# A change to a kernel

A Trainium2 kernel in Tile for eight cores. Each change is traced through the code before it is run; then its result is given, and at the end why.

## The inputs

From the reference program:

~~~python
kernel_name = 'mk_cond_seq_d1_seqx_r2_18eb6f'
_drawn_inputs = setup_float32
def setup_float32(seed: int=0):
    np.random.seed(seed)
    _w = jnp.asarray
    def _rec_inputs():
        import jax
        import jax.numpy as jnp
        _rk = jax.random.key(0)
        x = -0.0003929 + 0.9999 * jax.random.normal(jax.random.fold_in(_rk, 1), (8, 512, 512), jnp.float32)
        _lenS = 512 - jax.random.randint(jax.random.fold_in(_rk, 7), (8,), 0, max(1, 512 // 4) + 1, jnp.int32)
        _lenS2 = 512 - jax.random.randint(jax.random.fold_in(_rk, 8), (8,), 0, max(1, 512 // 4) + 1, jnp.int32)
        cond_256 = -0.0209273 + 1.04763 * jax.random.normal(jax.random.fold_in(_rk, 11), (8, 128), jnp.float32)
        return (x, cond_256)
    x, cond_256 = _rec_inputs()
    def _L0_cond_setup():
        import jax, jax.numpy as jnp
        import numpy as np
        EPS = 1e-06
        def act_quant(x):
            scale = 127.0 / jnp.clip(jnp.max(jnp.abs(x), axis=-1, keepdims=True), 1e-05, None)
            return jnp.clip(jnp.round(x * scale), -128.0, 127.0) / scale
        def weight_quant(w):
            scale = 1.0 / jnp.clip(jnp.mean(jnp.abs(w)), 1e-05, None)
            return jnp.clip(jnp.round(w * scale), -1.0, 1.0) / scale
        key = jax.random.key(0)
        k0, k1, k2, k3, k4 = jax.random.split(key, 5)
        B, S, D, FF, C = (4, 2048, 512, 2048, 128)
        return {'x': jax.random.normal(k0, (B, S, D), jnp.float32), 'cond': jax.random.normal(k1, (B, C), jnp.float32), 'norm_w': jax.random.normal(k2, (D, C), jnp.float32) * 0.02, 'up_w': jax.random.normal(k3, (2 * FF, D), jnp.float32) * 0.02, 'down_w': jax.random.normal(k4, (D, FF), jnp.float32) * 0.02}
    _L0_cond_all = _L0_cond_setup()
    _L0_cond_in = {k: v for k, v in _L0_cond_all.items() if k in ('norm_w', 'up_w', 'down_w')}
    del _L0_cond_all
    return {'x': x, 'cond_256': cond_256, 'L0_cond_norm_w': _L0_cond_in['norm_w'], 'L0_cond_up_w': _L0_cond_in['up_w'], 'L0_cond_down_w': _L0_cond_in['down_w']}
def setup_float32(seed=0):
    import zlib
    import numpy as np
    out = dict(_drawn_inputs(seed))
    spreads = {}
    factors = {}
    for name, (base, spread) in spreads.items():
        noise = np.random.default_rng([zlib.crc32(name.encode()), seed]).standard_normal(out[name].shape)
        drawn = base * np.exp(spread * noise) if base else spread * noise
        out[name] = jnp.asarray(drawn.astype(out[name].dtype))
    for name, factor in factors.items():
        out[name] = (out[name] * factor).astype(out[name].dtype)
    return out
def setup_inputs():
    return {k: jnp.asarray(v).astype(jnp.bfloat16) for k, v in setup_float32(0).items()}
~~~

## The kernel

This version passes the check below.

~~~python
from concourse import bass, mybir
from concourse.libnrt import ArmIdentity, get_dma_mask_from_physical
from concourse.masks import make_identity
ACT = mybir.ActivationFunctionType
OP = mybir.AluOpType
AX = mybir.AxisListType
ENG = mybir.EngineType
BF16 = mybir.dt.bfloat16
FP16 = mybir.dt.float16
FP32 = mybir.dt.float32
I16 = mybir.dt.int16
ALL = ("core_a", "core_b", "hbm")
P = 128
NT = 4
KT = 4
MAGIC = 1536.0
ARMS = 512
def chip_of(arm):
    first = int(arm) - int(arm) % 8
    return [ArmIdentity(first + i, n=ARMS) for i in range(8)]
def root_of(arm):
    (root,) = [core for core in chip_of(arm) if core.logical % 8 == 0]
    return root
def engine_mask(arm, root):
    return get_dma_mask_from_physical(int(arm) % 128, int(root) % 128)
def arrivals(root):
    return sum(engine_mask(core, root).bit_count() for core in chip_of(root) if core != root)
def input_shard_spec():
    return {
        "x": (ALL, None, None),
        "cond_256": (ALL, None),
        "L0_cond_up_w": (ALL, None),
        "L0_cond_down_w": (None, ALL),
    }
def kernel(tc, ins, outs):
    nc = tc.nc
    x, cond = ins["x"], ins["cond_256"]
    nw, up, down = ins["L0_cond_norm_w"], ins["L0_cond_up_w"], ins["L0_cond_down_w"]
    out = outs[0]
    groups = [list(range(8))]
    engines = {ENG.PE, ENG.DVE, ENG.Activation, ENG.Pool, ENG.SP}
    with (
        tc.sbuf_pool(name="const", bufs=1) as cp,
        tc.sbuf_pool(name="work", bufs=3) as wp,
        tc.psum_pool(name="ps", bufs=2) as pp,
    ):
        up0a = cp.tile([P, 8, 2, 128], BF16, name="up0a")
        up0b = cp.tile([P, 8, 2, 128], BF16, name="up0b")
        upT = [None] + [cp.tile([P, 8, KT, 128], BF16, name=f"upT{i}") for i in range(1, 4)]
        dnT = [cp.tile([P, 8, 4, 256], FP16, name=f"dnT{i}") for i in range(2)]
        stat = cp.tile([P, 8], FP32, name="stat")
        pieces = [(0, 0), (1, 256), (0, 256), (1, 0), (2, 0), (2, 256), (3, 0), (3, 256)]
        parts = [[(0, 256)]] * 6 + [[(0, 128), (128, 128)], [(0, 128), (128, 64), (192, 64)]]
        yg = [cp.tile([P, 8, 256], BF16, name=f"yg{i}") for i in range(len(pieces))]
        with (
            tc.collective(
                replica_groups=groups,
                shared_outs=[t[:] for t in (up0a, up0b, *upT[1:], *dnT, stat, *yg)],
                sems=7 + len(pieces),
            ) as cc,
            tc.manual_schedule(engines=engines),
        ):
            s_up, s_up0b = cc.sems[0:4], cc.sems[4]
            s_stat, s_dn, s_y = cc.sems[5], cc.sems[6], cc.sems[7:]
            ys = [cp.tile([P, 256], BF16, name=f"y{i}") for i in range(len(pieces))]
            def bcast(dst, src, sem):
                inc = cc.remote_dma_broadcast_einops(
                    dst, src, remote_sem=sem, repeat="R p f -> S p R f"
                )
                trig = cc.last_trigger
                cc.wait_inc(sem, inc, acquire=[dst])
                return trig
            x_sb = cp.tile([P, NT, 512], BF16, name="x_sb")
            up_sb = cp.tile([P, 4, 512], BF16, name="up_sb")
            dn_sb = cp.tile([P, 4, 256], BF16, name="dn_sb")
            nw_sb = cp.tile([P, KT, 128], BF16, name="nw_sb")
            cond_sb = cp.tile([P, 128], BF16, name="cond_sb")
            upr = up[:, :].rearrange("(f p) d -> p f d", p=P)
            xr = x[0].rearrange("(g p) d -> p g d", p=P)
            nc.sync.dma_start(out=up_sb[:, 0:1], in_=upr[:, 0:1])
            nc.scalar.dma_start(out=x_sb[:, 0:1], in_=xr[:, 0:1])
            nc.sync.dma_start(out=cond_sb[:], in_=cond[0:1, :].to_broadcast([P, 128]))
            nc.scalar.dma_start(out=nw_sb[:], in_=nw[:, :].rearrange("(p k) c -> p k c", k=KT))
            nc.sync.dma_start(out=x_sb[:, 1:2], in_=xr[:, 1:2])
            nc.sync.dma_start(out=up_sb[:, 1:2], in_=upr[:, 1:2])
            nc.sync.dma_start(out=up_sb[:, 2:3], in_=upr[:, 2:3])
            warm = cp.tile([P, 512], BF16, name="warm")
            nc.vector.memset(warm[:], 0.5)
            ident = cp.tile([P, P], BF16, name="ident")
            make_identity(nc, ident[:])
            ident_h = cp.tile([P, P], FP16, name="ident_h")
            nc.vector.tensor_copy(ident_h[:], ident[:])
            ident_f = cp.tile([P, P], FP32, name="ident_f")
            nc.vector.tensor_copy(ident_f[:], ident[:])
            ones = cp.tile([P, P], FP32, name="ones")
            nc.vector.memset(ones[:], 1.0)
            def warmup(n):
                wt = pp.tile([P, 512], FP32, name="po")
                for i in range(n):
                    nc.tensor.matmul(wt[:], warm[:, 0:128], warm[:], start=True, stop=True)
            eps = cp.tile([P, 1], FP32, name="eps")
            nc.vector.memset(eps[:], 1e-6)
            pre = cp.tile([P, 1], FP32, name="pre")
            nc.scalar.activation(pre[:], eps[:], ACT.Sqrt)
            upk = up_sb[:].rearrange("p f (c k) -> p f k c", k=KT)
            mine = [cp.tile([P, KT, 128], BF16, name=f"mineU{f}") for f in range(4)]
            tps = [None] * 4
            def up_transpose(f, name="tp"):
                tps[f] = pp.tile([P, KT, 128], BF16, name=name)
                for k in range(KT):
                    nc.tensor.transpose(tps[f][:, k], upk[:, f, k], ident[:])
            def up_send(f, eng, sem, k0=0, k1=KT, dst=None):
                op = nc.scalar.copy if eng is nc.scalar else nc.vector.tensor_copy
                ev = op(mine[f][:, k0:k1], tps[f][:, k0:k1])
                dst = upT[f] if dst is None else dst
                bcast(
                    dst[:].rearrange("p r k c -> p r (k c)"),
                    mine[f][:, k0:k1].rearrange("p k c -> p (k c)"),
                    sem,
                )
                return ev
            def after(dma, ev):
                tc.add_manual_dep(
                    dma.ins, ev.ins.name,
                    mybir.DependencyInfo(mybir.DependencyClass.Sync, mybir.DependencyReason.DATA),
                    reason="leave the DMA engines to the weight broadcasts",
                )
            ss = cp.tile([P, NT], FP32, name="ss")
            rstd = cp.tile([P, NT], FP32, name="rstd")
            cs = cp.tile([P, KT], FP32, name="cs")
            hT = cp.tile([P, KT, NT, 128], BF16, name="hT")
            def ssq(g):
                sq = wp.tile([P, 512], BF16, name="sq")
                nc.scalar.activation(sq[:], x_sb[:, g], ACT.Square, accum_out=ss[:, g:g + 1])
            minus = cp.tile([P, 1], FP32, name="minus")
            nc.vector.memset(minus[:], -MAGIC)
            neg_half = cp.tile([P, 2], FP32, name="neg_half")
            nc.vector.memset(neg_half[:], -0.5)
            rms = cp.tile([P, NT], FP32, name="rms")
            xns = [None] * NT
            def rstd_act(g):
                sl = slice(g, g + 1)
                nc.scalar.activation(rms[:, sl], ss[:, sl], ACT.Sqrt, bias=eps[:], scale=1.0 / 512)
                nc.vector.reciprocal(rstd[:, sl], rms[:, sl])
            def rstd_pool(sl):
                nc.vector.tensor_scalar(rms[:, sl], ss[:, sl], 1.0 / 512, 1e-6, OP.mult, OP.add)
                nc.gpsimd.tensor_tensor(rstd[:, sl], rms[:, sl], neg_half[:], OP.pow)
            def xnorm(g):
                xns[g] = wp.tile([P, 512], BF16, name="xn")
                nc.vector.tensor_scalar(xns[g][:], x_sb[:, g], rstd[:, g:g + 1], None, OP.mult)
            def col_scale(k):
                junk = wp.tile([P, 128], FP32, name="junk")
                nc.vector.tensor_tensor_reduce(
                    out=junk[:], in0=nw_sb[:, k], in1=cond_sb[:], op0=OP.mult, op1=OP.add,
                    scale=1.0, scalar=1.0, accum_out=cs[:, k:k + 1],
                )
            xts = [None] * NT
            def x_transpose(g):
                xts[g] = pp.tile([P, KT, 128], BF16, name="tp")
                xk = xns[g][:].rearrange("p (c k) -> p k c", k=KT)
                for k in range(KT):
                    nc.tensor.transpose(xts[g][:, k], xk[:, k], ident[:])
            def x_evac(g, k0=0, k1=KT):
                nc.vector.tensor_tensor(
                    hT[:, k0:k1, g], xts[g][:, k0:k1],
                    cs[:, k0:k1].unsqueeze(2).to_broadcast([P, k1 - k0, 128]), OP.mult
                )
            def x_evac_act(g):
                for k in range(KT):
                    nc.scalar.mul(hT[:, k, g], xts[g][:, k], cs[:, k:k + 1])
            warmup(4)
            up_transpose(0)
            up_send(0, nc.vector, s_up[0], 0, 2, up0a)
            up_send(0, nc.vector, s_up0b, 2, 4, up0b)
            ssq(0)
            warmup(3)
            col_scale(0)
            col_scale(1)
            rstd_act(0)
            xnorm(0)
            col_scale(2)
            col_scale(3)
            x_transpose(0)
            x_evac(0, 0, 2)
            x_evac(0, 2, 4)
            ssq(1)
            rstd_act(1)
            xnorm(1)
            up_transpose(1)
            ev1 = up_send(1, nc.scalar, s_up[1])
            up_transpose(2, "po")
            nc.scalar.activation(pre[:], eps[:], ACT.Gelu)
            after(nc.sync.dma_start(out=up_sb[:, 3:4], in_=upr[:, 3:4]), ev1)
            asum = cp.tile([P, 1], FP32, name="asum")
            junk2 = cp.tile([P, 1024], BF16, name="junk2")
            def dn_abs():
                nc.scalar.activation(
                    junk2[:], dn_sb[:].rearrange("p f c -> p (f c)"), ACT.Abs, accum_out=asum[:]
                )
                bcast(stat[:].rearrange("p (r f) -> p r f", f=1), asum[:], s_stat)
            mean = cp.tile([P, 1], FP32, name="mean")
            dq = cp.tile([P, 1024], FP16, name="dq")
            mineB = cp.tile([P, 4, 256], FP16, name="mineB")
            mineT = cp.tile([P, 4, 256], FP16, name="mineT")
            tot1 = cp.tile([P, 1], FP32, name="tot1")
            wsc = cp.tile([P, 1], FP32, name="wsc")
            pms = []
            def dn_total():
                nc.vector.tensor_reduce(out=tot1[:], in_=stat[:], axis=AX.X, op=OP.add)
            def dn_mean():
                pms.append(pp.tile([P, 1], FP32, name="tp"))
                nc.tensor.matmul(pms[0][:], ones[:], tot1[:], start=True, stop=True)
            def dn_scale():
                nc.vector.tensor_scalar(mean[:], pms[0][:], 1.0 / (512 * 2048), 1e-5, OP.mult, OP.max)
                nc.vector.reciprocal(wsc[:], mean[:])
            def dn_quant():
                nc.vector.tensor_scalar(
                    dq[:], dn_sb[:].rearrange("p f c -> p (f c)"), wsc[:], MAGIC, OP.mult, OP.add
                )
                nc.vector.tensor_scalar(dq[:], dq[:], MAGIC + 1, MAGIC - 1, OP.min, OP.max)
            pts = []
            def dn_transpose():
                pts.append(pp.tile([P, 2, 4, 128], FP16, name="tp"))
                for f in range(2):
                    for d in range(4):
                        nc.tensor.transpose(
                            pts[0][:, f, d], dq[:, d * 256 + f * 128: d * 256 + f * 128 + 128], ident_h[:]
                        )
            def dn_send():
                B11, B12, B21, B22 = (mineB[:, i] for i in range(4))
                T1, T2, T3, T4 = (mineT[:, i] for i in range(4))
                for f in range(2):
                    nc.scalar.activation(
                        mineB[:, 2 * f:2 * f + 2].rearrange("p b c -> p (b c)"),
                        pts[0][:, f].rearrange("p k c -> p (k c)"), ACT.Identity, bias=minus[:],
                    )
                inc = cc.remote_dma_broadcast_einops(
                    dnT[0][:].rearrange("p r b c -> p r (b c)"), mineB[:].rearrange("p b c -> p (b c)"),
                    remote_sem=s_dn, repeat="R p f -> S p R f",
                )
                nc.gpsimd.tensor_tensor(T1, B12, B11, OP.subtract)
                nc.gpsimd.tensor_tensor(T2, B22, T1, OP.subtract)
                nc.gpsimd.tensor_tensor(T3, B22, B12, OP.subtract)
                nc.gpsimd.tensor_tensor(T4, B21, T2, OP.subtract)
                inc += cc.remote_dma_broadcast_einops(
                    dnT[1][:].rearrange("p r b c -> p r (b c)"), mineT[:].rearrange("p b c -> p (b c)"),
                    remote_sem=s_dn, repeat="R p f -> S p R f",
                )
                cc.wait_inc(s_dn, inc, acquire=[t[:] for t in dnT])
            hbuf = [cp.tile([P, 16, 128], BF16, name=f"h{g}") for g in range(NT)]
            qbuf = hbuf
            amax = [cp.tile([P, 512], BF16, name=f"amax{g}") for g in range(NT)]
            def wup(j, r, k):
                if j:
                    return upT[j][:, r, k]
                return up0a[:, r, k] if k < 2 else up0b[:, r, k - 2]
            def up_half(g, j, r0, t, k0=0, k1=KT):
                for r in range(4):
                    for k in range(k0, k1):
                        nc.tensor.matmul(
                            t[:, r], wup(j, r0 + r, k), hT[:, k, g],
                            start=(r == 0 and k == 0), stop=(r == 3 and k == KT - 1),
                        )
            abt = {}
            def gate(g, j, gp):
                ge = wp.tile([P, 512], FP32, name="ge")
                nc.scalar.activation(ge[:], gp[:].rearrange("p r c -> p (r c)"), ACT.Gelu)
                return ge
            def mult(g, j, ge, vp):
                hq = hbuf[g][:].rearrange("p (r f) c -> p r f c", f=4)[:, :, j]
                nc.vector.tensor_tensor(
                    hq, vp[:], ge[:].rearrange("p (r c) -> p r c", r=4), OP.mult
                )
            def absmax(g, j):
                hq = hbuf[g][:].rearrange("p (r f) c -> p r f c", f=4)[:, :, j]
                am = amax[g]
                ab = am if j == 0 else wp.tile([P, 512], BF16, name="ab")
                nc.vector.tensor_scalar(
                    ab[:].rearrange("p (r c) -> p r c", r=4).bitcast(I16),
                    hq.bitcast(I16), 0x7FFF, None, OP.bitwise_and,
                )
                if j:
                    nc.vector.tensor_tensor(am[:], am[:], ab[:], OP.max)
            def up_tiles():
                return [pp.tile([P, 4, 128], FP32, name=n) for n in ("gp", "vp")]
            def up_quad(g, j, pe=(), pre=(), post=(), act=()):
                gp, vp = up_tiles()
                up_half(g, j, 4, gp)
                for f in pe:
                    f()
                ge = gate(g, j, gp)
                for f in act:
                    f()
                up_half(g, j, 0, vp)
                for f in pre:
                    f()
                mult(g, j, ge, vp)
                for f in post:
                    f()
                absmax(g, j)
            def up_first():
                t0, t1 = up_tiles(), up_tiles()
                up_half(0, 0, 4, t0[0], 0, 2)
                up_half(0, 0, 0, t0[1], 0, 2)
                x_transpose(1)
                x_evac(1)
                up_half(0, 0, 4, t0[0], 2, 4)
                ge0 = gate(0, 0, t0[0])
                up_half(0, 0, 0, t0[1], 2, 4)
                mult(0, 0, ge0, t0[1])
                absmax(0, 0)
                ev2 = up_send(2, nc.scalar, s_up[2])
                after(nc.sync.dma_start(out=x_sb[:, 2:4], in_=xr[:, 2:4]), ev2)
                nc.sync.dma_start(out=dn_sb[:], in_=down[:, :].rearrange("(f p) d -> p f d", p=P))
                up_half(1, 0, 4, t1[0])
                ge1 = gate(1, 0, t1[0])
                up_half(1, 0, 0, t1[1])
                mult(1, 0, ge1, t1[1])
                absmax(1, 0)
            cdeq = [cp.tile([P, 1], FP32, name=f"cdeq{g}") for g in range(NT)]
            scol = [cp.tile([P, 1], FP32, name=f"scol{g}") for g in range(NT)]
            sbc = [cp.tile([P, 128], FP32, name=f"sbc{g}") for g in range(NT)]
            a1s = [cp.tile([P, 128], BF16, name=f"a1_{g}") for g in range(NT)]
            def fold(g):
                am = amax[g]
                nc.vector.tensor_tensor(am[:, 0:256], am[:, 0:256], am[:, 256:512], OP.max)
                nc.vector.tensor_tensor(a1s[g][:], am[:, 0:128], am[:, 128:256], OP.max)
            cts = [None] * NT
            def col_transpose(g):
                cts[g] = pp.tile([P, 128], BF16, name="tp")
                nc.tensor.transpose(cts[g][:], a1s[g][:], ident[:])
            def col(g):
                a2 = wp.tile([P, 1], FP32, name="a2")
                nc.vector.tensor_reduce(out=a2[:], in_=cts[g][:], axis=AX.X, op=OP.max)
                a3 = wp.tile([P, 1], FP32, name="a3")
                nc.vector.tensor_scalar(a3[:], a2[:], 1e-5, 1.0 / 127.0, OP.max, OP.mult)
                nc.vector.reciprocal(scol[g][:], a3[:])
                nc.vector.tensor_scalar(cdeq[g][:], a3[:], mean[:], None, OP.mult)
            def scale_bc(g):
                t = pp.tile([P, 128], FP32, name="tp")
                nc.tensor.transpose(t[:], scol[g][:].to_broadcast([P, 128]), ident_f[:])
                nc.scalar.copy(sbc[g][:], t[:])
            qis = [cp.tile([P, 16, 128], I16, name=f"qi{g}") for g in range(NT)]
            def quant(g, j, eng=nc.vector):
                eng.tensor_tensor(
                    qis[g][:, 4 * j:4 * j + 4], hbuf[g][:, 4 * j:4 * j + 4],
                    sbc[g][:].unsqueeze(1).to_broadcast([P, 4, 128]), OP.mult,
                )
            def conv(g, j):
                b = slice(4 * j + (g == 1), 4 * j + 4, 1 + (g == 1))
                nc.scalar.copy(qbuf[g][:, b], qis[g][:, b])
            Ss = [cp.tile([P, 8, 128], FP16, name=f"S{i}") for i in range(1, 5)]
            S = {(a, i): Ss[i - 1] for a in (0,) for i in range(1, 5)}
            def mix(a, i, eng=nc.vector):
                A11, A12 = qis[a][:, 0::2], qis[a][:, 1::2]
                A21, A22 = qis[a + 1][:, 0::2], qis[a + 1][:, 1::2]
                x0, x1, op = {
                    1: (A21, A22, OP.add),
                    2: (S[a, 1][:], A11, OP.subtract),
                    3: (A11, A21, OP.subtract),
                    4: (qbuf[a][:, 1::2], S[a, 2][:], OP.subtract),
                }[i]
                eng.tensor_tensor(S[a, i][:], x0, x1, op)
            banks = {}
            bank_of = {1: "po", 6: "po", 7: "po", 4: "po", 2: "gp", 5: "vp", 3: "vp"}
            def product(a, i, c0=0, c1=256, bank=None):
                bank = bank_of[i] if bank is None else bank
                key = a, bank, c0 if i == 2 else 0
                first = i in (1, 2, 5)
                if key not in banks:
                    banks[key] = pp.tile([P, 512], FP32, name=bank)
                left = {
                    1: qbuf[a][:, 0::2], 2: qbuf[a][:, 1::2], 4: qbuf[a + 1][:, 1::2],
                    3: S[a, 4][:], 5: S[a, 1][:], 6: S[a, 2][:], 7: S[a, 3][:],
                }[i]
                right = {
                    1: dnT[0][:, :, 0], 2: dnT[0][:, :, 2], 3: dnT[0][:, :, 3],
                    5: dnT[1][:, :, 0], 6: dnT[1][:, :, 1], 7: dnT[1][:, :, 2], 4: dnT[1][:, :, 3],
                }[i]
                for r in range(8):
                    nc.tensor.matmul(
                        banks[key][:, c0:c1], left[:, r], right[:, r, c0:c1],
                        start=(first and r == 0), stop=(r == 7), skip_group_check=(not first),
                    )
            yt = {(a, i): cp.tile([P, 256], FP32, name=f"yt{i}_{a}") for a in (0,) for i in (11, 12, 22)}
            piece_of = {(a, c): n for n, (a, c) in enumerate(pieces)}
            def combine(a, i, c0=0, c1=256, bank=None):
                b = a + 1
                ca, cb = cdeq[a][:], cdeq[b][:]
                lo, hi = slice(0, 256), slice(256, 512)
                def y(g, c):
                    return ys[piece_of[g, c]][:]
                dst, scale, add = {
                    1: (yt[a, 11][:], ca, x_sb[:, a, lo]),
                    2: (y(a, 0), ca, yt[a, 11][:]),
                    6: (yt[a, 12][:], ca, x_sb[:, a, hi]),
                    5: (yt[a, 22][:], cb, x_sb[:, b, hi]),
                    7: (y(b, 256), cb, yt[a, 22][:]),
                    3: (y(a, 256), ca, yt[a, 12][:]),
                    4: (y(b, 0), cb, x_sb[:, b, lo]),
                }[i]
                cols = slice(c0, c1)
                key = a, bank_of[i] if bank is None else bank, c0 if i == 2 else 0
                nc.vector.scalar_tensor_tensor(
                    dst[:, cols], banks[key][:, cols], scale, add[:, cols], OP.mult, OP.add
                )
            pos = {}
            def down_mm(g, ids, c0, w=256, name="po"):
                if (g, c0) not in pos:
                    pos[g, c0] = (pp.tile([P, 512], FP32, name=name), [])
                po, done = pos[g, c0]
                h, off = c0 // 256, c0 % 256
                for i in ids:
                    nc.tensor.matmul(
                        po[:, 0:w], qbuf[g][:, i], dnT[0][:, i // 2, 2 * (i % 2) + h, off:off + w],
                        start=(not done), stop=(len(done) == 15),
                    )
                    done.append(i)
            def finish(n, part=0):
                g, c0 = pieces[n]
                p0, pw = parts[n][part]
                nc.vector.scalar_tensor_tensor(
                    ys[n][:, p0:p0 + pw], pos[g, c0 + p0][0][:, 0:pw], cdeq[g][:],
                    x_sb[:, g, c0 + p0:c0 + p0 + pw], OP.mult, OP.add
                )
            def collect():
                for arm in tc.SwitchCoreId([ENG.Pool, ENG.SP], n=ARMS):
                    rank = arm.logical % 8
                    root = root_of(arm)
                    for n, (g, c0) in enumerate(pieces):
                        for p0, pw in parts[n]:
                            cols = slice(p0, p0 + pw)
                            if rank:
                                cc.remote_dma(
                                    yg[n][:, rank, cols], ys[n][:, cols], remote_sem=s_y[n],
                                    pid=root.pa.pnc, routing_id=root.pa.rid,
                                    dma_engine_mask=engine_mask(arm, root),
                                )
                        if rank == 0:
                            cc.wait_inc(s_y[n], len(parts[n]) * arrivals(root), acquire=[yg[n][:]])
                            rows = out[:, g * 128:(g + 1) * 128, c0:c0 + 256].rearrange("r p d -> p r d")
                            nc.sync.dma_start(out=rows[:, 0], in_=ys[n][:])
                            nc.sync.dma_start(out=rows[:, 1:8], in_=yg[n][:, 1:8])
            def do(f, *a):
                return lambda: f(*a)
            up_first()
            up_quad(0, 1, pe=[do(up_transpose, 3)], act=[do(up_send, 3, nc.scalar, s_up[3])])
            up_quad(1, 1)
            ssq(2)
            ssq(3)
            rstd_pool(slice(2, 4))
            up_quad(0, 2, act=[dn_abs], post=[do(xnorm, 2)])
            up_quad(1, 2, post=[dn_total])
            xnorm(3)
            up_quad(0, 3, post=[do(x_transpose, 2), do(x_evac, 2)])
            up_quad(1, 3, pe=[dn_mean], act=[dn_scale, do(fold, 0)], post=[dn_quant])
            fold(1)
            up_quad(2, 0, pe=[do(col_transpose, 0)])
            dn_transpose()
            dn_send()
            col(0)
            up_quad(2, 1)
            col_transpose(1)
            col(1)
            scale_bc(0)
            for j in range(4):
                quant(0, j, nc.gpsimd)
            up_quad(2, 2, pe=[do(x_transpose, 3)], act=[do(x_evac_act, 3)])
            scale_bc(1)
            quant(1, 0)
            quant(1, 1, nc.gpsimd)
            quant(1, 2, nc.gpsimd)
            up_quad(2, 3)
            fold(2)
            up_quad(3, 0, act=[do(conv, 0, 0)])
            up_quad(3, 1, pe=[do(col_transpose, 2)], act=[do(conv, 0, 1)], pre=[do(col, 2), do(quant, 1, 3)])
            scale_bc(2)
            for j in range(4):
                quant(2, j, nc.gpsimd)
            mix(0, 1)
            mix(0, 2)
            up_quad(3, 2, act=[do(conv, 0, 2), do(conv, 0, 3)])
            mix(0, 3)
            mix(0, 4, nc.gpsimd)
            up_quad(3, 3)
            fold(3)
            product(0, 1)
            combine(0, 1)
            product(0, 2)
            mix(0, 3)
            col_transpose(3)
            col(3)
            combine(0, 2)
            product(0, 6)
            scale_bc(3)
            for j in range(4):
                conv(1, j)
            combine(0, 6)
            quant(3, 0)
            product(0, 5)
            combine(0, 5)
            quant(3, 1)
            product(0, 7)
            combine(0, 7)
            quant(3, 2)
            product(0, 3)
            combine(0, 3)
            quant(3, 3)
            for j in range(4):
                conv(2, j)
            for j in range(4):
                conv(3, j)
            product(0, 4)
            combine(0, 4)
            for n in range(4, 8):
                g, c0 = pieces[n]
                for i, (p0, pw) in enumerate(parts[n]):
                    down_mm(g, range(16), c0 + p0, pw, ("gp", "vp")[i % 2])
                    finish(n, i)
            collect()
~~~

## The check

Each version is built for the chip and then run in the instruction-level simulator with its race detector on. The run must end, and the outputs must be finite and agree with the reference within bounds. A version can fail by a data race, a semaphore race, a deadlock, NaN or inf, wrong values, a read of memory that it has not written, or a refusal by the build. The simulator fills memory that was never written with NaN and refuses most reads of bytes that still belong to an earlier tile. Tile gives a tile its slot at its first write; tiles of one tag take their slots in the order in which the code first writes them, while other ready work may be reordered; a deadlock over slots is found when the kernel is built.

## Change 1, to the kernel above

~~~diff
--- before.py
+++ after.py
@@ -271,19 +271,23 @@
                 nc.vector.tensor_tensor(
                     hq, vp[:], ge[:].rearrange("p (r c) -> p r c", r=4), OP.mult
                 )
-            def absmax(g, j):
+            def absval(g, j):
                 hq = hbuf[g][:].rearrange("p (r f) c -> p r f c", f=4)[:, :, j]
-                am = amax[g]
-                ab = am if j == 0 else wp.tile([P, 512], BF16, name="ab")
+                ab = wp.tile([P, 512], BF16, name="ab") if j else amax[g]
                 nc.vector.tensor_scalar(
                     ab[:].rearrange("p (r c) -> p r c", r=4).bitcast(I16),
                     hq.bitcast(I16), 0x7FFF, None, OP.bitwise_and,
                 )
+                return ab
+            def absmax(g, j, between=()):
+                ab = absval(g, j)
+                for f in between:
+                    f()
                 if j:
-                    nc.vector.tensor_tensor(am[:], am[:], ab[:], OP.max)
+                    nc.vector.tensor_tensor(amax[g][:], amax[g][:], ab[:], OP.max)
             def up_tiles():
                 return [pp.tile([P, 4, 128], FP32, name=n) for n in ("gp", "vp")]
-            def up_quad(g, j, pe=(), pre=(), post=(), act=()):
+            def up_quad(g, j, pe=(), pre=(), post=(), act=(), between=()):
                 gp, vp = up_tiles()
                 up_half(g, j, 4, gp)
                 for f in pe:
@@ -297,7 +301,7 @@
                 mult(g, j, ge, vp)
                 for f in post:
                     f()
-                absmax(g, j)
+                absmax(g, j, between)
             def up_first():
                 t0, t1 = up_tiles(), up_tiles()
                 up_half(0, 0, 4, t0[0], 0, 2)
@@ -480,38 +484,35 @@
             mix(0, 1)
             mix(0, 2)
             up_quad(3, 2, act=[do(conv, 0, 2), do(conv, 0, 3)])
+            mix(0, 4, nc.gpsimd)
+            up_quad(3, 3, post=[do(product, 0, 1)], between=[do(combine, 0, 1)])
             mix(0, 3)
-            mix(0, 4, nc.gpsimd)
-            up_quad(3, 3)
             fold(3)
-            product(0, 1)
-            combine(0, 1)
             product(0, 2)
-            mix(0, 3)
-            col_transpose(3)
-            col(3)
+            for j in range(4):
+                conv(1, j)
             combine(0, 2)
             product(0, 6)
-            scale_bc(3)
-            for j in range(4):
-                conv(1, j)
+            col_transpose(3)
             combine(0, 6)
-            quant(3, 0)
+            col(3)
             product(0, 5)
             combine(0, 5)
+            product(0, 7)
+            scale_bc(3)
+            combine(0, 7)
+            quant(3, 0)
             quant(3, 1)
-            product(0, 7)
-            combine(0, 7)
-            quant(3, 2)
             product(0, 3)
             combine(0, 3)
+            quant(3, 2)
+            for j in range(4):
+                conv(2, j)
+            product(0, 4)
+            combine(0, 4)
             quant(3, 3)
             for j in range(4):
-                conv(2, j)
-            for j in range(4):
                 conv(3, j)
-            product(0, 4)
-            combine(0, 4)
             for n in range(4, 8):
                 g, c0 = pieces[n]
                 for i, (p0, pw) in enumerate(parts[n]):
~~~

### Trace

1. Hunks in order.
 - `absmax` is split: `absval(g, j)` writes `ab` (tag `ab`, or `amax[g]` for j = 0), then `between` callbacks run, then the max into `amax[g]`.
 - `up_quad` gains `between` and hands it to `absmax`.
 - `mix(0, 4, nc.gpsimd)` now precedes `up_quad(3, 3)`, while `mix(0, 3)` is issued once, after it. Previously `mix(0, 3)` was issued twice.
 - `product(0, 1)` becomes a `post` of `up_quad(3, 3)` (PSUM tag `po`), and `combine(0, 1)` a `between`.
 - The tail is reordered: conv of groups 1 and 2, `col_transpose(3)`, `col(3)`, `scale_bc(3)`, the quants of group 3, products 7, 3, 4 and their combines. No semaphore, shape or tile size changes.

2. Does the split keep the maximum right? For j = 0, `ab` is `amax[g]`; `absval` writes it and the `if j` skips the max. For j = 1..3, a fresh `ab` is written, then `nc.vector.tensor_tensor(amax[g][:], amax[g][:], ab[:], OP.max)`. The calls in `up_first`, `absmax(0, 0)` and `absmax(1, 0)`, use the default empty `between`. The tile still carries `name="ab"`, 3 slots of 1 KiB, one allocation per call with j > 0. While `combine(0, 1)` runs between write and read, no other `ab` is allocated. The values match the old code.

3. Has S4 its inputs when `mix(0, 4)` moves ahead of `mix(0, 3)`? The table entry is `4: (qbuf[a][:, 1::2], S[a, 2][:], OP.subtract)`. S2 comes from `mix(0, 2)`, issued just before `up_quad(3, 2)`. The odd blocks of `qbuf[0]`, namely 1, 3, ..., 15, come from `conv(0, 0)` to `conv(0, 3)`; the last two sit in the `act` list of `up_quad(3, 2)`. S3 is not an operand. On Pool the neighbours before it are `quant(2, j)`, which write `qis[2]`, so nothing it reads was written by the preceding Pool work. All operands are SBUF, legal for GpSimd. The dictionary also forms `S[a, 1][:]`, which is only a view. The inputs are written earlier under the same names.

4. Does one issue of `mix(0, 3)` suffice? It reads `qis[0][:, 0::2]` and `qis[1][:, 0::2]`. The last writer of `qis[1]` is `quant(1, 3)` in the `pre` of `up_quad(3, 1)`; `qis[0]` was finished by the four gpsimd quants before `up_quad(2, 2)`. Nothing later writes either. Its only consumer is `7: S[a, 3][:]`, and `product(0, 7)` comes after. The dropped issue wrote identical bytes, so no reader loses its producer.

5. Can `product(0, 1)` run inside `up_quad(3, 3)`? `left` is `qbuf[0][:, 0::2]`, blocks 0 to 14, finished by the convs of step 3. `right` is `dnT[0][:, :, 0]`, acquired by `cc.wait_inc(s_dn, inc, acquire=[t[:] for t in dnT])` in `dn_send`, issued before `up_quad(2, 1)`. Its tile is tag `po`; the four tags gp, vp, po, tp with two slots of one bank each make 8 banks, unchanged. The earlier `po` tiles are the two warmups and `up_transpose(2, "po")`; their last uses are long issued. At r = 0 `start` is true, and r = 1..7 accumulate in columns 0:256. The bank differs from the quad's gp and vp, so the flag clears nothing live there: the Trainium skill (PSUM page) gives a first matmul's clearing as its own 2 KiB bank.

6. Could `combine(0, 1)` meet an unfinished bank or missing operands? It reads `banks[(0, "po", 0)]`, created in the `post`, which runs before `absmax` and its `between`, so the key exists. Its scale is `cdeq[0]`, written by `col(0)`; the addend is `x_sb[:, 0, 0:256]`, loaded first. The output `yt[0, 11]` is FP32 SBUF. On Vector the order is mult, bitwise_and, combine, max; Tile places the waits for PE to Vector on the tracked tile, and the next `po` writer, `product(0, 6)`, comes after `combine(0, 1)` in the code, giving a tracked write-after-read.

7. Do the accumulating banks still hold the right sums? Walk the new order.
 - `po`: P1, read by combine 1; P6 added, read by combine 6; P7 added, read by combine 7; P4 added, read by combine 4.
 - `gp`: P2 with start, read by combine 2 together with `yt[0, 11]`.
 - `vp`: P5 with start, read by combine 5; P3 added, read by combine 3.
 Before the change the sequence was 1, 2, 6, 5, 7, 3, 4, and it still is. Each combine is issued before the next product into its bank. `yt` 12 is written by combine 6 before combine 3 reads it, and 22 by combine 5 before combine 7. The partial sums are preserved.

8. Group 3's chain: `fold(3)` after `up_quad(3, 3)` writes `a1s[3]`; then `col_transpose(3)`, `col(3)`, `scale_bc(3)`, `quant(3, 0)`, ..., `quant(3, 3)`, then `conv(3, 0..3)`. `cts[3]` is set before `col(3)` reads it; `sbc[3]` before the first quant; all of `qis[3]` before `conv(3, j)`. `conv(1, j)` copies odd blocks (4j+1, 4j+3) and is issued before product 4, which reads `qbuf[1][:, 1::2]`. `conv(2, j)` needs `qis[2]`, written by gpsimd earlier; `down_mm(2, ...)` is later. Every consumer follows its producer.

9. Can the slots or queues form a cycle? Tag `tp`: `col_transpose(3)` and then the `scale_bc(3)` tile, same order as before; the two tiles they replace belong to group 2 and have been read. Tag `gp`: quad (3,2), quad (3,3), product 2, then piece 4's tile, which replaces quad (3,3)'s, last read by its gate. Piece 5's tile replaces product 2's, released by combine 2. Tag `vp`: quad (3,3), product 5 with 3, then piece 6's second part replacing the quad's, read by mult; piece 7's second part replaces product 5's, released by combine 3. Each release reader is issued ahead of the write that needs the slot, and every tracked dependency points backwards in the code, so queues that follow this order cannot close a loop.

10. `ys` pieces 0 to 3 are still all written before `collect()`, whose sends and waits `len(parts[n]) * arrivals(root)` are untouched. The count per semaphore does not move.

11. Weighing: the riskiest new access is `combine(0, 1)` on the `po` bank inside `up_quad(3, 3)`; it is closed by `product(0, 1)` standing in `post`, ahead of `absmax(g, j, between)`, with `product(0, 6)` issued after the combine. The second is the single `mix(0, 3)`, closed by its place before `product(0, 7)`. No fault was found, and the forecast is that the version passes.

Verdict before the run: it passes the check (chance of passing: 93 in 100).

### Result

The version passed the check.

## Why change 1 passed

A near version read memory that it had not written, or went out of bounds:

~~~text
concourse.bass_interp.WorkerFailure: Worker process crashed during simulation: 1 (exit code 1), 2 (exit code 1), 3 (exit code 1), 5 (exit code 1), 8 (exit code 1)
Worker 1 raised RuntimeError: Attempt to read data for sbuf tensor qi3_271 (id: 96) accessed memory that's uninitialized
(The other workers' errors are in this exception's `raised`, and on stderr.)
~~~

From that version to this one (the hunks that bear on the fault; 4 others are left out):

~~~diff
--- before.py
+++ after.py
@@ -507,9 +509,9 @@
             for j in range(4):
                 conv(2, j)
-            for j in range(4):
-                conv(3, j)
             product(0, 4)
             combine(0, 4)
             quant(3, 3)
+            for j in range(4):
+                conv(3, j)
             for n in range(4, 8):
                 g, c0 = pieces[n]
~~~

The weakest place is the tail of group 3. `conv(3, j)` copies `qis[3][:, 4j:4j+4]` into `qbuf[3]`, and only `quant(3, j)` writes those blocks. After change 1, `quant(3, 3)` stands ahead of the loop with `conv(3, j)`, so all 16 blocks are written before any is copied and before `down_mm(3, ...)` reads `qbuf[3]`.

In the near version the loop with `conv(3, j)` came before `product(0, 4)`, `combine(0, 4)` and `quant(3, 3)`. Its last trip, j = 3, read blocks 12 to 15 of `qis[3]`, which no earlier line had written. The message names the tensor, "qi3_271", and says "uninitialized"; it does not name the reader, but in the printed code only `conv(3, j)` reads `qis[3]`, and `conv(3, 3)` is the trip that stood ahead of its `quant(3, 3)`.

The rule comes from the code and the message: Tile orders a read after the writes that precede it in the code, and it cannot make a read wait for a write placed later. A missing wait was not the fault.

The other moves hold as well. `product(0, 1)` precedes `combine(0, 1)` inside `up_quad(3, 3)`, each combine precedes the next product into its bank, and the single `mix(0, 3)` precedes `product(0, 7)`. These moves raised no error in this run; a chip was not run.

The trace in hindsight. Step 8 decided it: "all of `qis[3]` before `conv(3, j)`" is exactly the order that the near version broke. The counts agree on recount: 3 slots of 1 KiB for `ab`, four PSUM tags with two slots each for 8 banks, and the product order 1, 2, 6, 5, 7, 3, 4. The last step ranked `combine(0, 1)` and the single `mix(0, 3)` as the riskiest; the near version's error lay in the conv and quant order instead, which the trace had closed briefly. The pass settles the doubts over slots at the build and over accumulation in the simulator. No step rested on left-out lines.

To carry over. When a tail of block-wise producers and consumers is reordered, match each consumer loop's last index with the producer of that block: here `conv(3, 3)` must come after `quant(3, 3)` in the code, because the framework orders reads only after writes that precede them.
